# Recalibrated step costs, split semaphore-hop delays and a new selection rule in the list scheduler that sets per-engine instruction order and PSUM bank assignment

A Trainium2 kernel in raw Bass, reviewed for correctness before it was run.

## The reference

~~~python
import numpy as np
import jax
import jax.numpy as jnp
def _softmax(x, axis=-1):
    return jax.nn.softmax(x, axis=axis)
def _gelu(x):
    return jax.nn.gelu(x, approximate=True)
def _silu(x):
    return jax.nn.silu(x)
def _sigmoid(x):
    return jax.nn.sigmoid(x)
def _layernorm(x, axis=-1, eps=1e-05):
    m = jnp.mean(x, axis=axis, keepdims=True)
    v = jnp.var(x, axis=axis, keepdims=True)
    return (x - m) / jnp.sqrt(v + eps)
def _scatter_add(tgt, idx, src, axis=0):
    return tgt.at[idx].add(src)
def _segment_sum(src, seg, n):
    return jax.ops.segment_sum(src, seg, n)
kernel_name = 'mk_seq_preln_d1_jaxref_r8_70b0e6'
def setup_inputs(seed: int=0):
    np.random.seed(seed)
    _w = jnp.asarray
    def _L0_attn_setup():
        import jax, jax.numpy as jnp
        import numpy as np
        B, S, E = (2, 256, 256)
        H = 16
        D = E // H
        def _rope(x):
            s, d = (x.shape[1], x.shape[3])
            pos = jnp.arange(s, dtype=jnp.float32)[:, None]
            theta = jnp.repeat(-jnp.arange(0, d, 2, dtype=jnp.float32) / d, 2)
            theta = jnp.power(10000.0, theta)
            angles = pos * theta[None, :]
            cos = jnp.cos(angles)[None, :, None, :]
            sin = jnp.sin(angles)[None, :, None, :]
            x_shift = jnp.stack((-x[..., 1::2], x[..., ::2]), axis=-1).reshape(x.shape)
            return x * cos + x_shift * sin
        key = jax.random.key(seed)
        ks = jax.random.split(key, 9)
        sc = 1.0 / np.sqrt(E)
        return {'x': jax.random.normal(ks[0], (B, S, E), jnp.float32), 'Wq': jax.random.normal(ks[1], (E, E), jnp.float32) * sc, 'bq': jax.random.normal(ks[2], (E,), jnp.float32) * 0.01, 'Wk': jax.random.normal(ks[3], (E, E), jnp.float32) * sc, 'bk': jax.random.normal(ks[4], (E,), jnp.float32) * 0.01, 'Wv': jax.random.normal(ks[5], (E, E), jnp.float32) * sc, 'bv': jax.random.normal(ks[6], (E,), jnp.float32) * 0.01, 'Wo': jax.random.normal(ks[7], (E, E), jnp.float32) * sc, 'bo': jax.random.normal(ks[8], (E,), jnp.float32) * 0.01}
    _L0_attn_in = _L0_attn_setup()
    def _L0_ffn_setup():
        import jax, jax.numpy as jnp
        import numpy as np
        B, S, H, I = (1, 64, 256, 768)
        def _quantized_matmul(x, w, scale):
            wq = w.astype(jnp.float8_e4m3fn).astype(x.dtype)
            y = jnp.einsum('bsi,io->bso', x, wq)
            return y * scale
        key = jax.random.key(seed)
        ks = jax.random.split(key, 7)
        return {'x': jax.random.normal(ks[0], (B, S, H), dtype=jnp.float32), 'gate_w': jax.random.normal(ks[1], (H, I), dtype=jnp.float32) * 0.02, 'up_w': jax.random.normal(ks[2], (H, I), dtype=jnp.float32) * 0.02, 'down_w': jax.random.normal(ks[3], (I, H), dtype=jnp.float32) * 0.02, 'gate_scale': jax.random.uniform(ks[4], (I,), dtype=jnp.float32, minval=0.5, maxval=1.5), 'up_scale': jax.random.uniform(ks[5], (I,), dtype=jnp.float32, minval=0.5, maxval=1.5), 'down_scale': jax.random.uniform(ks[6], (H,), dtype=jnp.float32, minval=0.5, maxval=1.5)}
    _L0_ffn_in = _L0_ffn_setup()
    _d = {'L0_attn_x': _L0_attn_in['x'], 'L0_attn_Wq': _L0_attn_in['Wq'], 'L0_attn_bq': _L0_attn_in['bq'], 'L0_attn_Wk': _L0_attn_in['Wk'], 'L0_attn_bk': _L0_attn_in['bk'], 'L0_attn_Wv': _L0_attn_in['Wv'], 'L0_attn_bv': _L0_attn_in['bv'], 'L0_attn_Wo': _L0_attn_in['Wo'], 'L0_attn_bo': _L0_attn_in['bo'], 'L0_ffn_gate_w': _L0_ffn_in['gate_w'], 'L0_ffn_up_w': _L0_ffn_in['up_w'], 'L0_ffn_down_w': _L0_ffn_in['down_w'], 'L0_ffn_gate_scale': _L0_ffn_in['gate_scale'], 'L0_ffn_up_scale': _L0_ffn_in['up_scale'], 'L0_ffn_down_scale': _L0_ffn_in['down_scale']}
    _x0 = _d['L0_attn_x']
    _d['L0_attn_x'] = jax.random.normal(jax.random.fold_in(jax.random.key(seed), 1), (1, 1024, 256), dtype=_x0.dtype)
    del _x0
    return _d
def reference(L0_attn_x, L0_attn_Wq, L0_attn_bq, L0_attn_Wk, L0_attn_bk, L0_attn_Wv, L0_attn_bv, L0_attn_Wo, L0_attn_bo, L0_ffn_gate_w, L0_ffn_up_w, L0_ffn_down_w, L0_ffn_gate_scale, L0_ffn_up_scale, L0_ffn_down_scale):
    def _L0_attn_ref(x, Wq, bq, Wk, bk, Wv, bv, Wo, bo):
        import jax, jax.numpy as jnp
        import numpy as np
        B, S, E = (2, 256, 256)
        H = 16
        D = E // H
        def _rope(x):
            s, d = (x.shape[1], x.shape[3])
            pos = jnp.arange(s, dtype=jnp.float32)[:, None]
            theta = jnp.repeat(-jnp.arange(0, d, 2, dtype=jnp.float32) / d, 2)
            theta = jnp.power(10000.0, theta)
            angles = pos * theta[None, :]
            cos = jnp.cos(angles)[None, :, None, :]
            sin = jnp.sin(angles)[None, :, None, :]
            x_shift = jnp.stack((-x[..., 1::2], x[..., ::2]), axis=-1).reshape(x.shape)
            return x * cos + x_shift * sin
        b, s, e = x.shape
        xq = (jnp.einsum('bse,fe->bsf', x, Wq) + bq).reshape(b, s, H, D)
        xk = (jnp.einsum('bse,fe->bsf', x, Wk) + bk).reshape(b, s, H, D)
        xv = (jnp.einsum('bse,fe->bsf', x, Wv) + bv).reshape(b, s, H, D)
        xq = _rope(xq)
        xk = _rope(xk)
        scores = jnp.einsum('bqhd,bkhd->bhqk', xq, xk) / jnp.sqrt(jnp.float32(D))
        causal = jnp.triu(jnp.ones((s, s), bool), k=1)
        scores = jnp.where(causal[None, None], -jnp.inf, scores)
        attn = jax.nn.softmax(scores, axis=-1)
        out = jnp.einsum('bhqk,bkhd->bqhd', attn, xv).reshape(b, s, e)
        return jnp.einsum('bse,fe->bsf', out, Wo) + bo
    def _L0_ffn_ref(x, gate_w, up_w, down_w, gate_scale, up_scale, down_scale):
        import jax, jax.numpy as jnp
        import numpy as np
        B, S, H, I = (1, 64, 256, 768)
        def _quantized_matmul(x, w, scale):
            wq = w.astype(jnp.float8_e4m3fn).astype(x.dtype)
            y = jnp.einsum('bsi,io->bso', x, wq)
            return y * scale
        gate = jax.nn.silu(_quantized_matmul(x, gate_w, gate_scale))
        up = _quantized_matmul(x, up_w, up_scale)
        fuse = gate * up
        return _quantized_matmul(fuse, down_w, down_scale)
    x = L0_attn_x
    x = x + _L0_attn_ref(_layernorm(x, axis=-1), L0_attn_Wq, L0_attn_bq, L0_attn_Wk, L0_attn_bk, L0_attn_Wv, L0_attn_bv, L0_attn_Wo, L0_attn_bo)
    x = x + _L0_ffn_ref(_layernorm(x, axis=-1), L0_ffn_gate_w, L0_ffn_up_w, L0_ffn_down_w, L0_ffn_gate_scale, L0_ffn_up_scale, L0_ffn_down_scale)
    return x
_drawn_inputs = setup_inputs
def setup_inputs(seed=0):
    import zlib
    import numpy as np
    out = dict(_drawn_inputs(seed))
    spreads = {}
    factors = {'L0_attn_bq': 33.177,
     'L0_attn_bk': 31.291,
     'L0_attn_bv': 5.721,
     'L0_attn_bo': 5.959,
     'L0_ffn_gate_scale': 5.342,
     'L0_ffn_up_scale': 6.194,
     'L0_ffn_down_scale': 6.024}
    for name, (base, spread) in spreads.items():
        noise = np.random.default_rng([zlib.crc32(name.encode()), seed]).standard_normal(out[name].shape)
        drawn = base * np.exp(spread * noise) if base else spread * noise
        out[name] = jnp.asarray(drawn.astype(out[name].dtype))
    for name, factor in factors.items():
        out[name] = (out[name] * factor).astype(out[name].dtype)
    return out
~~~

## The kernel before

This version passed the check below.

Parts that the change does not touch are left out, as marked.

~~~python
import numpy as np
import concourse.bass as bass
from concourse import mybir
from concourse.alu_op_type import AluOpType as ALU
from contextlib import ExitStack
P = 128
class Plan:
    HOP = 170.0
    def __init__(self):
        self.steps, self.last = {}, {}
    def add(self, step, engine, ns, after=(), banks=0, keeps=False, frees=None, late=0.0):
        kind = step[0]
        after = [a for a in (*after, self.last.get(kind)) if a is not None]
        self.steps[step] = (engine, ns, after, banks, frees, late)
        self.last[kind] = step
    @staticmethod
    def choose(bank_free, banks, t):
        if banks == 2:
            pairs = [(max(t, bank_free[b][0], bank_free[b + 1][0]), b) for b in range(0, 8, 2)
                     if b in bank_free and b + 1 in bank_free]
            return [min(pairs)[1], min(pairs)[1] + 1] if pairs else None
        singles = [(max(t, bank_free[b][0]), b ^ 1 in bank_free, b) for b in bank_free]
        return [min(singles)[2]] if singles else None
    def solve(self):
        steps = self.steps
        behind, users = {}, {k: [] for k in steps}
        for k, (_, _, after, _, _, _) in steps.items():
            for a in after:
                users[a].append(k)
        todo = {k: len(v[2]) for k, v in steps.items()}
        topo = [k for k in steps if not todo[k]]
        for k in topo:
            for u in users[k]:
                todo[u] -= 1
                if not todo[u]:
                    topo.append(u)
        assert len(topo) == len(steps), "a circle of steps"
        for k in reversed(topo):
            behind[k] = steps[k][1] + steps[k][5] + max([behind[u] for u in users[k]], default=0.0)
        todo = {k: len(v[2]) for k, v in steps.items()}
        ready = {k for k in steps if not todo[k]}
        end, free_at = {}, {}
        bank_free = {b: (0.0, None) for b in range(8)}
        held = {}
        order, banks_of, former = {}, {}, {}
        while ready:
            best = None
            for k in ready:
                engine, ns, after, banks, frees, late = steps[k]
                t = free_at.get(engine, 0.0)
                for a in after:
                    hop = 0.0 if steps[a][0] == engine else self.HOP
                    t = max(t, end[a] + hop)
                if banks:
                    mine = self.choose(bank_free, banks, t)
                    if mine is None:
                        continue
                    t = max(t, max(bank_free[b][0] for b in mine))
                key = (t, -behind[k], str(k))
                if best is None or key < best[0]:
                    best = (key, k, t)
            assert best, "no step can start"
            _, k, t = best
            engine, ns, after, banks, frees, late = steps[k]
            ready.discard(k)
            if banks:
                mine = self.choose(bank_free, banks, t)
                former[k] = [bank_free.pop(b)[1] for b in mine]
                banks_of[k] = held[k] = mine
            order.setdefault(engine, []).append(k)
            free_at[engine] = t + ns
            end[k] = t + ns + late
            if frees is not None:
                for b in held.pop(frees):
                    bank_free[b] = (end[k] + self.HOP, k)
            for u in users[k]:
                todo[u] -= 1
                if not todo[u]:
                    ready.add(u)
        return order, banks_of, former, max(end.values())
def plan_steps(T, TC, NG, G, FK, C, units, pieces, exps, first_piece, first_exp, first_pv, weight_pieces):
    p = Plan()
    ROUND_AT = 60000.0
    U, NC = len(units), T // TC
    def at(kind, n, least=0):
        return (kind, n) if n >= least else None
    for t in range(T):
        p.add(("x_in", t), f"dma_x{t}", 2700.0 + 1500.0 * min(t, 4))
    for i in range(4):
        p.add(("w_in", i), f"dma_w{i}", 4300.0 + 1500.0 * i)
    for i in range(3):
        p.add(("turn_w", i), "tensor", 700.0, [("w_in", i)], banks=1)
        p.add(("w_copy", i), "scalar", 478.0, [("turn_w", i)], frees=("turn_w", i))
    p.add(("turn_w", 3), "tensor", 430.0, [("w_in", 3)], banks=1)
    p.add(("w_copy", 3), "scalar", 478.0, [("turn_w", 3), ("w_copy", 2)], frees=("turn_w", 3))
    for t in range(T):
        p.add(("stats", t), "vector", 550.0, [("x_in", t), at("xn", t - 2)])
        p.add(("power", t), "gpsimd", 464.0, [("stats", t)])
        p.add(("xn", t), "vector", 210.0, [("power", t), at("turn_xn", t - 4)])
        p.add(("bo", t), "gpsimd", 700.0, [("xn", t), at("bo", t - 1)])
        p.add(("turn_xn", t), "tensor", 220.0, [("xn", t)], banks=1)
        p.add(("xn_copy", t), "scalar", 264.0, [("turn_xn", t), at("qkv", t - 4)], frees=("turn_xn", t))
        p.add(("qkv", t), "tensor", 2600.0, [("xn_copy", t), ("w_copy", 2)], banks=2)
        p.add(("bias", t), "vector", 940.0, [("qkv", t), at("rope", t - 2)], frees=("qkv", t))
        p.add(("rope", t), "gpsimd", 2850.0, [("bias", t), at("rope_sum", t - 2)])
        p.add(("rope_sum", t), "vector", 600.0, [("rope", t), at("rest", t - 2)])
        p.add(("p1", t), "scalar", 520.0, [("rope_sum", t), at("place", t - 2)])
        p.add(("rest", t), "vector", 600.0, [("p1", t), at("p3", t - 2)])
        p.add(("p2", t), "scalar", 520.0, [("rest", t)])
        p.add(("p3", t), "gpsimd", 1113.0, [("p2", t)])
        p.add(("place", t), "vector", 1250.0, [("p3", t), at("turn_stack", 4 * (t - 2) + 3)])
        for b in range(4):
            n = 4 * t + b
            p.add(("turn_stack", n), "tensor", 450.0, [("place", t), at("turn_stack", n - 1)], banks=1)
            if b == 0:
                p.add(("stack_dve", t), "vector", 600.0, [("turn_stack", n)], frees=("turn_stack", n))
            else:
                p.add(("stack_act", 3 * t + b - 1), "scalar", 904.0, [("turn_stack", n), at("stack_act", 3 * t + b - 2)],
                      frees=("turn_stack", n))
    N = len(weight_pieces)
    p.add(("rounding_begins", 0), "clock", ROUND_AT)
    for n in range(N):
        p.add(("raw", n), "sync", 100.0, [at("rounded", n - 2), ("rounding_begins", 0)], late=2500.0)
        p.add(("exponent", n), "vector", 540.0, [("raw", n)])
        p.add(("round", n), "gpsimd", 1700.0, [("exponent", n)])
        p.add(("check", n), "vector", 270.0, [("round", n), at("rounded", n - 1)])
        p.add(("rounded", n), "gpsimd", 841.0, [("check", n)])
    for u, (c, g) in enumerate(units):
        last_stack = TC * (c + 1) - 1
        for m, (_, _, _, w, _) in enumerate(pieces[u]):
            n = first_piece[u] + m
            p.add(("max", u, m), "tensor", w / 2.4 + 3.0,
                  [("stack_act", 3 * last_stack + 2), ("stack_dve", last_stack), flat(pieces, first_piece, n - 1, "max"),
                   flat(pieces, first_piece, n - 2, "taken")], banks=1)
            p.add(("taken", u, m), "vector", w / 0.96 + 70.0, [("max", u, m)], frees=("max", u, m))
        p.add(("neg", u), "vector", 450.0, [("taken", u, len(pieces[u]) - 1), at("shift", u - 2)])
        p.add(("shift", u), "tensor", 150.0, [("neg", u)], banks=1)
        p.add(("shift_copy", u), "scalar", 478.0, [("shift", u), at("shift_in", u - 2)], frees=("shift", u))
        p.add(("shift_in", u), "sync", 200.0, [("shift_copy", u)], late=2300.0)
        for m, (j, pair, q0) in enumerate(exps[u]):
            e, n = first_exp[u] + m, first_pv[u] + j
            p.add(("score", u, m), "tensor", 2 * (C - q0) / 2.4 + 6.0,
                  [("shift_in", u), ("stack_act", 3 * T - 1), ("stack_dve", T - 1), flat(exps, first_exp, e - 1, "score"),
                   flat(exps, first_exp, e - 2, "exp")], banks=2)
            p.add(("exp", u, m), "scalar", 2 * (C - q0) / 1.2 + 190.0,
                  [("score", u, m), flat([e[::2] for e in exps], first_pv, n - 2, "pv")], frees=("score", u, m))
            if pair == 1:
                if j >= TC * c:
                    p.add(("mask", u, j), "gpsimd", 594.0, [("exp", u, m)])
                p.add(("pv", u, j), "tensor", 940.0 * (C - q0) / C,
                      [("exp", u, m), ("mask", u, j) if j >= TC * c else None, ("o_copy", u - 1) if u and j == 0 else None],
                      banks=1 if j == 0 else 0)
        p.add(("o_copy", u), "scalar", 478.0, [("pv", u, exps[u][-1][0]), at("turn_o", u - 2)], frees=("pv", u, 0))
        p.add(("turn_o", u), "tensor", 440.0, [("o_copy", u)], banks=1)
        p.add(("norm", u), "vector", 550.0, [("turn_o", u), at("norm", u - 1)], frees=("turn_o", u))
    for t in range(T):
        c = t // TC
        p.add(("turn_attn", t), "tensor", 220.0, [("norm", NG * (c + 1) - 1)], banks=1)
        p.add(("attn_copy", t), "scalar", 264.0, [("turn_attn", t), at("project", t - 2)], frees=("turn_attn", t))
        p.add(("project", t), "tensor", 880.0, [("attn_copy", t), ("w_copy", 3)], banks=1)
        p.add(("resid", t), "vector", 335.0, [("project", t), ("bo", T - 1)], frees=("project", t))
        p.add(("stats2", t), "vector", 550.0, [("resid", t), at("xn2", t - 2)])
        p.add(("power2", t), "gpsimd", 464.0, [("stats2", t)])
        p.add(("xn2", t), "vector", 210.0, [("power2", t), at("turn_xn2", t - 2)])
        p.add(("turn_xn2", t), "tensor", 220.0, [("xn2", t)], banks=1)
        free = [("gate_up", FK * c - 1)] if c else []
        p.add(("xh", t), "scalar", 264.0, [("turn_xn2", t)] + free)
        p.add(("xl", t), "vector", 335.0, [("xh", t)], frees=("turn_xn2", t))
    for n in range(FK * NC):
        c, it = divmod(n, FK)
        p.add(("gate_up", n), "tensor", 1730.0, [("xl", TC * (c + 1) - 1), ("rounded", N - 1), at("fuse", n - 2)], banks=2)
        p.add(("tanh", n), "scalar", 571.0, [("gate_up", n), at("fuse", n - 2)])
        p.add(("fuse", n), "vector", 1300.0, [("tanh", n), at("fl", n - 2)], frees=("gate_up", n))
        p.add(("fh", n), "scalar", 520.0, [("fuse", n), at("down", n - 2)])
        p.add(("fl", n), "gpsimd", 1225.0, [("fh", n)])
        p.add(("down", n), "tensor", 900.0, [("fl", n), at("scaled", 2 * c - 1) if it == 0 else None],
              banks=2 if it == 0 else 0)
    for c in range(NC):
        for b in range(2):
            k = 2 * c + b
            p.add(("scaled", k), "vector", 600.0, [("down", FK * (c + 1) - 1), at("out", k - 2)],
                  frees=("down", FK * c) if b else None)
            p.add(("out", k), "gpsimd", 1225.0, [("scaled", k), at("store", k - 2)])
            p.add(("store", k), "sync", 100.0, [("out", k)], late=2300.0)
    return p.solve()
def flat(lists, first, n, kind):
    if n < 0:
        return None
    u = max(i for i in range(len(lists)) if first[i] <= n)
    if kind == "pv":
        return (kind, u, n - first[u])
    return (kind, u, n - first[u])
def build(nc, x, Wq, bq, Wk, bk, Wv, bv, Wo, bo, gate_w, up_w, down_w, gate_scale, up_scale,
          down_scale, cos_t, sin_t, causal, ident, out):
    fp32, bf16, fp32r, i32 = mybir.dt.float32, mybir.dt.bfloat16, mybir.dt.float32r, mybir.dt.int32
    ACT = mybir.ActivationFunctionType
    AX = mybir.AxisListType
    S, E = x.shape[1], x.shape[2]
    H, D = 16, 16
    F = gate_w.shape[1]
    T = S // P
    EK = E // P
    FK = F // P
    C = 512
    NC = S // C
    TC = C // P
    G = 4
    NG = H // G
    SCALE = 1.0 / float(np.sqrt(D))
    STACK = 6 * D
    ROWS = STACK + 2
    X_LOADS = [(0, 1), (1, 2), (2, 4), (4, T)]
    Q_SLOTS = [(0, 1, 3), (3, 1, 2), (5, 1, 1)]
    K_SLOTS = [(1, 2, 3), (0, 4, 2), (2, 1, 1)]
    units = [(c, g) for c in range(NC) for g in range(NG)]
    pieces = []
    for c, g in units:
        pieces.append([])
        for t in range(TC * c, TC * c + TC):
            for h in range(G):
                for k0 in range(0, (t + 1) * P, C):
                    w = min(C, (t + 1) * P - k0)
                    pieces[-1].append((h, t, k0, w, k0 + w == (t + 1) * P))
    exps = [[(j, pair, max(0, (j - TC * c) * P)) for j in range(TC * (c + 1)) for pair in range(2)]
            for c, g in units]
    first_piece = [sum(len(p) for p in pieces[:u]) for u in range(len(units) + 1)]
    first_exp = [sum(len(e) for e in exps[:u]) for u in range(len(units) + 1)]
    first_pv = [n // 2 for n in first_exp]
    WP = 384
# ... lines 230 to 232 left out
    weight_pieces += [(2, kt, 0) for kt in range(0, FK)]
    order, banks_of, former, _ = plan_steps(T, TC, NG, G, FK, C, units, pieces, exps,
                                            first_piece, first_exp, first_pv, weight_pieces)
    ctx = ExitStack()
    with ctx:
        def sb(name, shape, dt=fp32, scope=ctx):
            return scope.enter_context(nc.sbuf_tensor(name, shape, dt))
        def sem(name):
            return ctx.enter_context(nc.semaphore(name))
# ... lines 242 to 267 left out
        max_junk = sb("max_junk", [P, 2, C], bf16)
        stats = sb("stats", [P, 2, 6])
        mean_var = sb("mean_var", [P, 2, 2])
        var_eps = sb("var_eps", [P, 2, 1])
        rstd = sb("rstd", [P, 2, 1])
        stats2 = sb("stats2", [P, 2, 6])
        mean_var2 = sb("mean_var2", [P, 2, 2])
        var_eps2 = sb("var_eps2", [P, 2, 1])
# ... lines 276 to 278 left out
        early = ExitStack()
        def sa(name, shape, dt=fp32):
            return sb(name, shape, dt, early)
        w_in = sa("w_in", [P, 4, EK, E])
# ... lines 283 to 285 left out
        sin_sb = sa("sin_sb", [P, T, D])
        xn = sa("xn", [P, 4, E])
        xn_t = sa("xn_t", [P, 4, EK, P])
        qk = sa("qk", [P, 2, 2 * E])
# ... lines 290 to 298 left out
        attn_t = sb("attn_t", [P, 2, EK, P])
        xn2 = sb("xn2", [P, 2, E])
        xh = sb("xh", [P, EK, C], fp32r)
        xl = sb("xl", [P, EK, C], fp32r)
        tanh_sb = sb("tanh_sb", [P, 2, C])
        gated = sb("gated", [P, 2, C])
        fuse = sb("fuse", [P, 2, C])
        fh = sb("fh", [P, 2, C], fp32r)
        fl = sb("fl", [P, 2, C], fp32r)
        scaled = sb("scaled", [P, 2, 2, E])
        out_sb = sb("out_sb", [P, 2, 2, E])
        ps = ctx.enter_context(nc.psum_tensor("ps", [P, 8, C], fp32))
        x_in = [sem(f"x_in{n}") for n in range(len(X_LOADS))]
        qkv_w_in = [sem(f"qkv_w_in{i}") for i in range(3)]
        wo_in, bias_in, rope_in = sem("wo_in"), sem("bias_in"), sem("rope_in")
        ident_in, mask_in, scale_in, bo_in, ones_in = (sem("ident_in"), sem("mask_in"), sem("scale_in"),
                                                       sem("bo_in"), sem("ones_in"))
        raw_in = [sem(f"raw_in{i}") for i in range(2)]
        shift_in = [sem(f"shift_in{u}") for u in range(len(units))]
        stored = [sem(f"stored{k}") for k in range(2 * NC)]
        half_set, ones_set, v_pads_set, ident_ready = (sem("half_set"), sem("ones_set"), sem("v_pads_set"),
# ... lines 320 to 344 left out
        w_dst = [w_gate, w_up, w_down]
        piece_width = [min(WP, w_dst[m].shape[2] - c0) for m, _, c0 in weight_pieces]
        @block.sync
        def _(sp):
            for n, (t0, t1) in enumerate(X_LOADS):
                sp.dma_start(x_sb[:, t0:t1, :], x[0, t0 * P:t1 * P, :].rearrange("(t p) e -> p t e", p=P)
                             ).then_inc(x_in[n], 16)
                if n < 3:
                    sp.dma_start(w_in[:, n, :, :], (Wq, Wk, Wv)[n].rearrange("(b p) e -> p b e", p=P)
# ... lines 354 to 357 left out
            sp.dma_start(k_stack[STACK:ROWS, :, :],
                         ones_row[:, :].unsqueeze(1).to_broadcast([2, H, S])).then_inc(ones_in, 16)
            for step in order["sync"]:
                kind, n = step
                if kind == "raw":
                    m, kt, c0 = weight_pieces[n]
                    if n >= 2:
# ... lines 365 to 379 left out
            for s in stored:
                sp.wait_ge(s, 16)
        @block.gpsimd
        def _(pool):
            nc.gpsimd.memset(minus_half[:, :], -0.5).then_inc(half_set, 1)
            pool.wait_ge(half_set, 1)
            nc.gpsimd.memset(ones_row[:, :], 1.0).then_inc(ones_set, 1)
            pool.wait_ge(ones_set, 1)
            for step in order["gpsimd"]:
                kind, n = step[:2]
                if kind == "power":
                    pool.wait_ge(var_ready, n + 1)
                    nc.gpsimd.tensor_tensor(rstd[:, n % 2, :], var_eps[:, n % 2, :], minus_half[:, :],
                                            ALU.pow).then_inc(rstd_ready, 1)
                elif kind == "bo":
                    if n == 0:
                        pool.wait_ge(bo_in, 16)
                    pool.wait_ge(xn_ready, n + 1)
                    nc.gpsimd.tensor_tensor(x_sb[:, n, :], x_sb[:, n, :], bo_bc[:, :], ALU.add).then_inc(bo_added, 1)
                elif kind == "rope":
                    if n == 0:
                        pool.wait_ge(rope_in, 32)
# ... lines 402 to 406 left out
                    s = sin_sb[:, n, :].rearrange("p (i two) -> p i two", two=2)
                    nc.gpsimd.tensor_tensor(qk_cos[:, n % 2, :].rearrange("p (h d) -> p h d", d=D),
                                            qk[:, n % 2, :].rearrange("p (h d) -> p h d", d=D),
                                            cos_sb[:, n, :].unsqueeze(1).to_broadcast([P, 2 * H, D]), ALU.mult)
                    for a in range(2):
                        last = nc.gpsimd.tensor_tensor(o[:, :, :, a], v[:, :, :, 1 - a],
                                                       s[:, :, a].unsqueeze(1).to_broadcast([P, 2 * H, D // 2]), ALU.mult)
                    last.then_inc(rope_mul, 1)
                elif kind == "p3":
                    pool.wait_ge(p2_ready, n + 1)
                    if n >= 2:
                        pool.wait_ge(placed, n - 1)
                    nc.gpsimd.tensor_tensor(part[2][:, n % 2, :], rest[:, n % 2, :], part[1][:, n % 2, :],
                                            ALU.subtract).then_inc(p3_ready, 1)
                elif kind == "round":
                    raw, e = w_raw[:, n % 2, 0:piece_width[n]], w_exp[:, n % 2, 0:piece_width[n]]
                    pool.wait_ge(exponent_ready, n + 1)
                    nc.gpsimd.tensor_tensor(raw, raw, e, ALU.add).then_inc(piece_cut, 1)
                    pool.wait_ge(piece_cut, 2 * n + 1)
                    nc.gpsimd.tensor_tensor(raw, raw, e, ALU.subtract).then_inc(piece_cut, 1)
                elif kind == "rounded":
                    m, kt, c0 = weight_pieces[n]
                    w = piece_width[n]
                    pool.wait_ge(piece_checked, n + 1)
                    nc.gpsimd.tensor_tensor(w_dst[m][:, kt, c0:c0 + w], w_raw[:, n % 2, 0:w], w_chk[:, 0:w],
                                            ALU.add).then_inc(piece_rounded, 1)
                elif kind == "mask":
                    u, j = step[1:]
                    c, g = units[u]
                    i = j - TC * c
                    k = first_pv[u] + j
                    pool.wait_ge(exp_done, 2 * (k + 1))
                    block_ = probs[:, k % 2, :, i * P:(i + 1) * P]
                    nc.gpsimd.affine_select(out=block_, in_=block_, compare_op=ALU.is_ge, fill=0.0, base=0,
                                            pattern=[[0, G], [1, P]], channel_multiplier=-1).then_inc(masked, 1)
                elif kind == "power2":
                    pool.wait_ge(var2_ready, n + 1)
                    nc.gpsimd.tensor_tensor(rstd2[:, n % 2, :], var_eps2[:, n % 2, :], minus_half[:, :],
                                            ALU.pow).then_inc(rstd2_ready, 1)
                elif kind == "fl":
                    pool.wait_ge(fh_ready, n + 1)
                    nc.gpsimd.tensor_tensor(fl[:, n % 2, :], fuse[:, n % 2, :], fh[:, n % 2, :].bitcast(fp32),
                                            ALU.subtract).then_inc(fl_ready, 1)
                elif kind == "out":
                    pool.wait_ge(scaled_done, n + 1)
                    if n >= 2:
                        pool.wait_ge(stored[n - 2], 16)
                    nc.gpsimd.tensor_tensor(out_sb[:, n % 2, :, :], scaled[:, n % 2, :, :],
                                            x_sb[:, 2 * n:2 * n + 2, :], ALU.add).then_inc(out_ready, 1)
        @block.scalar
        def _(act):
            act.dma_start(ident_sb[:, :], ident).then_inc(ident_in, 16)
            for i, b in enumerate((bq, bk, bv)):
# ... lines 460 to 462 left out
            act.dma_start(sin_sb[:, :, :], sin_t.rearrange("(t p) d -> p t d", p=P)).then_inc(rope_in, 16)
            act.dma_start(bo_bc[:, :], bo.rearrange("(a n) -> a n", a=1).to_broadcast([P, E])).then_inc(bo_in, 16)
            act.dma_start(down_bc[:, :], down_scale.rearrange("(a n) -> a n", a=1).to_broadcast([P, E])).then_inc(scale_in, 16)
            act.dma_start(gate_col[:, :], gate_scale.rearrange("(a p) -> p a", p=P),
# ... lines 467 to 470 left out
            nc.scalar.copy(ident_bf[:, :], ident_sb[:, :]).then_inc(ident_ready, 1)
            for step in order["scalar"]:
                kind, n = step[:2]
                if kind == "w_copy":
                    act.wait_ge(w_turned, n + 1)
                    dst = w_t[:, :, n * E:(n + 1) * E] if n < 3 else wo_t[:, :, :]
                    nc.scalar.copy(dst, ps[:, banks_of["turn_w", n][0], :].rearrange("p (k f) -> p k f", k=EK)
                                   ).then_inc(w_copied, 1)
                elif kind == "xn_copy":
# ... lines 480 to 482 left out
                    nc.scalar.copy(xn_t[:, n % 4, :, :],
                                   ps[:, banks_of["turn_xn", n][0], 0:EK * P].rearrange("p (k s) -> p k s", k=EK)
                                   ).then_inc(xn_copied, 1)
                elif kind == "p1":
# ... lines 487 to 493 left out
                elif kind == "stack_act":
# ... lines 495 to 497 left out
                    nc.scalar.copy((q_stack, k_stack)[b // 2][0:STACK, 8 * (b % 2):8 * (b % 2) + 8, t * P:(t + 1) * P],
                                   ps[0:STACK, bank, :].bitcast(bf16).rearrange("p (h s) -> p h s", h=8)
                                   ).then_inc(stack_act, 1)
                elif kind == "exp":
                    u, m = step[1:]
                    j, pair, q0 = exps[u][m]
                    k = first_pv[u] + j
                    b0, b1 = banks_of["score", u, m]
                    act.wait_ge(scored, first_exp[u] + m + 1)
                    if k >= 2:
                        act.wait_ge(pv_done, k - 1)
                    nc.scalar.activation(probs[:, k % 2, 2 * pair:2 * pair + 2, q0:C],
                                         ps[:, b0:b1 + 1:b1 - b0, q0:C], ACT.Exp, scale=SCALE).then_inc(exp_done, 1)
                elif kind == "shift_copy":
                    act.wait_ge(shift_turned, n + 1)
                    if n >= 2:
                        act.wait_ge(shift_in[n - 2], 32)
                    nc.scalar.copy(max_rows[:, n % 2, :],
                                   ps[0:2 * G, banks_of["shift", n][0], 0:C // 2].bitcast(bf16)).then_inc(shift_copied, 1)
                elif kind == "o_copy":
                    act.wait_ge(pv_done, first_pv[n + 1])
# ... lines 519 to 528 left out
                elif kind == "xh":
                    c, i = divmod(n, TC)
                    act.wait_ge(xn2_turned, n + 1)
                    if c >= 1 and i == 0:
                        act.wait_ge(gu_done, FK * c)
                    nc.scalar.copy(xh[:, :, i * P:(i + 1) * P],
                                   ps[:, banks_of["turn_xn2", n][0], 0:EK * P].rearrange("p (k s) -> p k s", k=EK)
                                   ).then_inc(xh_ready, 1)
                elif kind == "tanh":
                    it = n % FK
                    act.wait_ge(gu_done, n + 1)
                    if n >= 2:
                        act.wait_ge(fuse_done, n - 1)
                    nc.scalar.activation(tanh_sb[:, n % 2, :], ps[:, banks_of["gate_up", n][0], :], ACT.Tanh,
                                         scale=half_gate[:, it:it + 1]).then_inc(tanh_done, 1)
                elif kind == "fh":
                    act.wait_ge(fuse_done, n + 1)
                    if n >= 2:
                        act.wait_ge(down_done, n - 1)
                    nc.scalar.copy(fh[:, n % 2, :], fuse[:, n % 2, :]).then_inc(fh_ready, 1)
        @block.vector
        def _(dve):
            n_steps = [0]
            def then_wait(ins):
                n_steps[0] += 1
                ins.then_inc(dve_step, 1)
                dve.wait_ge(dve_step, n_steps[0])
            nc.vector.memset(v_ones[:, :, :, D + 1:32], 0.0)
            nc.vector.memset(v_ones[:, :, :, D:D + 1], 1.0).then_inc(v_pads_set, 1)
            for step in order["vector"]:
                kind, n = step[:2]
                if kind == "stats":
                    dve.wait_ge(x_in[[t1 > n for _, t1 in X_LOADS].index(True)], 16)
                    i = n % 2
                    then_wait(nc.vector.bn_stats(stats[:, i, :], x_sb[:, n, :]))
                    then_wait(nc.vector.bn_aggr(mean_var[:, i, :], stats[:, i, :]))
                    nc.vector.tensor_scalar(var_eps[:, i, :], mean_var[:, i, 1:2], 1e-5, None, ALU.add).then_inc(var_ready, 1)
                elif kind == "xn":
                    dve.wait_ge(rstd_ready, n + 1)
                    if n >= 4:
                        dve.wait_ge(xn_turned, n - 3)
                    nc.vector.tensor_scalar(xn[:, n % 4, :], x_sb[:, n, :], mean_var[:, n % 2, 0:1], rstd[:, n % 2, :],
                                            ALU.subtract, ALU.mult).then_inc(xn_ready, 1)
                elif kind == "bias":
                    b0, b1 = banks_of["qkv", n]
                    if n == 0:
# ... lines 575 to 579 left out
                    nc.vector.tensor_tensor(v_ones[:, n, :, 0:D], ps[:, b1, 0:E].rearrange("p (h d) -> p h d", d=D),
                                            bias_bc[:, 2 * E:3 * E].rearrange("p (h d) -> p h d", d=D), ALU.add).then_inc(v_biased, 1)
                elif kind == "rope_sum":
                    dve.wait_ge(rope_mul, n + 1)
                    if n >= 2:
# ... lines 585 to 593 left out
                elif kind == "place":
# ... lines 595 to 598 left out
                    for side, slots in enumerate((Q_SLOTS, K_SLOTS)):
                        for p, (first, step_, count) in enumerate(slots):
                            dst = stacked[:, i, side * H:(side + 1) * H, first:first + step_ * (count - 1) + 1:step_, :]
                            src = part[p][:, i, side * E:(side + 1) * E].rearrange("p (h d) -> p h d", d=D)
                            last = nc.vector.tensor_copy(dst, src.unsqueeze(2).to_broadcast([P, H, count, D]))
                    last.then_inc(placed, 1)
                elif kind == "stack_dve":
                    dve.wait_ge(stack_turned, 4 * n + 1)
                    nc.vector.tensor_copy(q_stack[0:STACK, 0:8, n * P:(n + 1) * P],
                                          ps[0:STACK, banks_of["turn_stack", 4 * n][0], :].bitcast(bf16)
                                          .rearrange("p (h s) -> p h s", h=8)).then_inc(stack_dve, 1)
                elif kind == "exponent":
                    w = piece_width[n]
                    dve.wait_ge(raw_in[n % 2], 16 * (n // 2 + 1))
                    then_wait(nc.vector.tensor_scalar(w_exp[:, n % 2, 0:w].bitcast(i32), w_raw[:, n % 2, 0:w].bitcast(i32),
                                                      0x7F800000, None, ALU.bitwise_and))
                    nc.vector.tensor_scalar(w_exp[:, n % 2, 0:w], w_exp[:, n % 2, 0:w], 2.0 ** -6, 1.5 * 2.0 ** 20,
                                            ALU.max, ALU.mult).then_inc(exponent_ready, 1)
                elif kind == "check":
                    w = piece_width[n]
                    dve.wait_ge(piece_cut, 2 * (n + 1))
                    if n >= 1:
                        dve.wait_ge(piece_rounded, n)
                    nc.vector.tensor_scalar(w_chk[:, 0:w], w_raw[:, n % 2, 0:w], float(np.finfo(np.float32).max) / 464.0,
                                            0.0, ALU.mult, ALU.mult).then_inc(piece_checked, 1)
                elif kind == "taken":
                    u, m = step[1:]
                    h, t, k0, w, diagonal = pieces[u][m]
                    k = first_piece[u] + m
# ... lines 628 to 640 left out
                elif kind == "neg":
# ... lines 642 to 644 left out
                    if c >= 1:
                        then_wait(nc.vector.tensor_tensor(max_all[:, i, :], maxes[:, i, 0, :], maxes[:, i, 1, :], ALU.max))
                        top = max_all[:, i, :]
                    if n >= 2:
                        dve.wait_ge(shift_turned, n - 1)
                    top = top.rearrange("p (t h) -> p t h", h=G)
                    then_wait(nc.vector.tensor_scalar(neg_max[:, i, :, 0, :], top, -1.0, None, ALU.mult))
                    nc.vector.scalar_tensor_tensor(neg_max[:, i, :, 1, :], top, -1.0, neg_max[:, i, :, 0, :],
                                                   ALU.mult, ALU.subtract).then_inc(neg_ready, 1)
# ... lines 654 to 667 left out
                elif kind == "stats2":
                    i = n % 2
                    dve.wait_ge(resid_done, n + 1)
                    then_wait(nc.vector.bn_stats(stats2[:, i, :], x_sb[:, n, :]))
                    then_wait(nc.vector.bn_aggr(mean_var2[:, i, :], stats2[:, i, :]))
                    nc.vector.tensor_scalar(var_eps2[:, i, :], mean_var2[:, i, 1:2], 1e-5, None, ALU.add).then_inc(var2_ready, 1)
                elif kind == "xn2":
                    dve.wait_ge(rstd2_ready, n + 1)
# ... lines 676 to 705 left out
                if step == ("bias", 0):
                    dve.wait_ge(scale_in, 48)
                    then_wait(nc.vector.tensor_scalar(half_gate[:, :], gate_col[:, :], 0.5, None, ALU.mult))
        @block.tensor
        def _(pe):
            empties = {"w_copy": w_copied, "xn_copy": xn_copied, "bias": v_biased, "stack_dve": stack_dve,
                       "stack_act": stack_act, "shift_copy": shift_copied, "o_copy": o_copied, "norm": normed,
                       "attn_copy": attn_copied, "resid": resid_done, "xl": xl_ready, "fuse": fuse_done,
                       "scaled": scaled_done}
            def emptied(step):
                if step[0] == "taken":
                    return max_taken, first_piece[step[1]] + step[2] + 1
# ... lines 718 to 720 left out
            for step in order["tensor"]:
# ... lines 722 to 726 left out
                if kind == "turn_w":
                    if n == 0:
                        pe.wait_ge(ident_in, 16)
                    pe.wait_ge(qkv_w_in[n] if n < 3 else wo_in, 16)
                    for k in range(EK):
                        for b in range(EK):
# ... lines 733 to 833 left out
                elif kind == "gate_up":
# ... lines 835 to 838 left out
                    if n == 0:
                        pe.wait_ge(piece_rounded, len(weight_pieces))
                    if n >= 2:
                        pe.wait_ge(fuse_done, n - 1)
# ... lines 843 to 860 left out
_INS = ['L0_attn_x', 'L0_attn_Wq', 'L0_attn_bq', 'L0_attn_Wk', 'L0_attn_bk', 'L0_attn_Wv', 'L0_attn_bv',
        'L0_attn_Wo', 'L0_attn_bo', 'L0_ffn_gate_w', 'L0_ffn_up_w', 'L0_ffn_down_w', 'L0_ffn_gate_scale',
        'L0_ffn_up_scale', 'L0_ffn_down_scale']
def _constants():
    S, D, C = 1024, 16, 512
# ... lines 866 to 873 left out
def kernel(**inputs):
# ... lines 875 to 878 left out
    for name, a in [(n, inputs[n]) for n in _INS] + list(_constants().items()):
        a = np.ascontiguousarray(a)
        arrays[f"in_{name}_dram"] = a
        args.append(nc.dram_tensor(f"in_{name}_dram", a.shape, mybir.dt.from_np(a.dtype), kind="ExternalInput").ap())
    out = nc.dram_tensor("out_0_dram", (1, 1024, 256), mybir.dt.float32, kind="ExternalOutput").ap()
# ... lines 884 to 887 left out
~~~

## The change

The build-time planner should predict engine timing more closely, so the instruction orders it emits fit the machine better. Step durations are corrected, and a hop into the tensor engine is charged 290 ns while other hops are charged 200 ns. Selection now finds the earliest step that can start, gathers rivals on the same engine within a `PATIENCE` window, and takes the one with the most work behind it plus a `FAVOUR` bonus. Both tables are empty here, so the rule stays earliest-start-first with ties broken by remaining path.

~~~diff
--- before.py
+++ after.py
@@ -3,12 +3,15 @@
 from concourse import mybir
 from concourse.alu_op_type import AluOpType as ALU
 from contextlib import ExitStack
 P = 128
+PATIENCE = {}
+FAVOUR = {}
 class Plan:
-    HOP = 170.0
-    def __init__(self):
+    HOP, HOP_TO_PE = 200.0, 290.0
+    def __init__(self, patience, favour):
         self.steps, self.last = {}, {}
+        self.patience, self.favour = patience, favour
     def add(self, step, engine, ns, after=(), banks=0, keeps=False, frees=None, late=0.0):
         kind = step[0]
         after = [a for a in (*after, self.last.get(kind)) if a is not None]
         self.steps[step] = (engine, ns, after, banks, frees, late)
@@ -43,25 +46,27 @@
         bank_free = {b: (0.0, None) for b in range(8)}
         held = {}
         order, banks_of, former = {}, {}, {}
         while ready:
-            best = None
+            starts = {}
             for k in ready:
                 engine, ns, after, banks, frees, late = steps[k]
                 t = free_at.get(engine, 0.0)
                 for a in after:
-                    hop = 0.0 if steps[a][0] == engine else self.HOP
+                    hop = 0.0 if steps[a][0] == engine else self.HOP_TO_PE if engine == "tensor" else self.HOP
                     t = max(t, end[a] + hop)
                 if banks:
                     mine = self.choose(bank_free, banks, t)
                     if mine is None:
                         continue
                     t = max(t, max(bank_free[b][0] for b in mine))
-                key = (t, -behind[k], str(k))
-                if best is None or key < best[0]:
-                    best = (key, k, t)
-            assert best, "no step can start"
-            _, k, t = best
+                starts[k] = t
+            assert starts, "no step can start"
+            first = min(starts, key=lambda k: (starts[k], str(k)))
+            rivals = [k for k in starts if steps[k][0] == steps[first][0]
+                      and starts[k] <= starts[first] + self.patience.get(steps[k][0], 0.0)]
+            k = max(rivals, key=lambda k: (behind[k] + self.favour.get(k[0], 0.0), -starts[k], str(k)))
+            t = starts[k]
             engine, ns, after, banks, frees, late = steps[k]
             ready.discard(k)
             if banks:
                 mine = self.choose(bank_free, banks, t)
@@ -78,9 +83,9 @@
                 if not todo[u]:
                     ready.add(u)
         return order, banks_of, former, max(end.values())
 def plan_steps(T, TC, NG, G, FK, C, units, pieces, exps, first_piece, first_exp, first_pv, weight_pieces):
-    p = Plan()
+    p = Plan(PATIENCE, FAVOUR)
     ROUND_AT = 60000.0
     U, NC = len(units), T // TC
     def at(kind, n, least=0):
         return (kind, n) if n >= least else None
@@ -93,17 +98,17 @@
         p.add(("w_copy", i), "scalar", 478.0, [("turn_w", i)], frees=("turn_w", i))
     p.add(("turn_w", 3), "tensor", 430.0, [("w_in", 3)], banks=1)
     p.add(("w_copy", 3), "scalar", 478.0, [("turn_w", 3), ("w_copy", 2)], frees=("turn_w", 3))
     for t in range(T):
-        p.add(("stats", t), "vector", 550.0, [("x_in", t), at("xn", t - 2)])
+        p.add(("stats", t), "vector", 735.0, [("x_in", t), at("xn", t - 2)])
         p.add(("power", t), "gpsimd", 464.0, [("stats", t)])
-        p.add(("xn", t), "vector", 210.0, [("power", t), at("turn_xn", t - 4)])
-        p.add(("bo", t), "gpsimd", 700.0, [("xn", t), at("bo", t - 1)])
+        p.add(("xn", t), "vector", 323.0, [("power", t), at("turn_xn", t - 4)])
+        p.add(("bo", t), "gpsimd", 687.0, [("xn", t), at("bo", t - 1)])
         p.add(("turn_xn", t), "tensor", 220.0, [("xn", t)], banks=1)
         p.add(("xn_copy", t), "scalar", 264.0, [("turn_xn", t), at("qkv", t - 4)], frees=("turn_xn", t))
         p.add(("qkv", t), "tensor", 2600.0, [("xn_copy", t), ("w_copy", 2)], banks=2)
         p.add(("bias", t), "vector", 940.0, [("qkv", t), at("rope", t - 2)], frees=("qkv", t))
-        p.add(("rope", t), "gpsimd", 2850.0, [("bias", t), at("rope_sum", t - 2)])
+        p.add(("rope", t), "gpsimd", 2830.0, [("bias", t), at("rope_sum", t - 2)])
         p.add(("rope_sum", t), "vector", 600.0, [("rope", t), at("rest", t - 2)])
         p.add(("p1", t), "scalar", 520.0, [("rope_sum", t), at("place", t - 2)])
         p.add(("rest", t), "vector", 600.0, [("p1", t), at("p3", t - 2)])
         p.add(("p2", t), "scalar", 520.0, [("rest", t)])
@@ -120,11 +125,11 @@
     N = len(weight_pieces)
     p.add(("rounding_begins", 0), "clock", ROUND_AT)
     for n in range(N):
         p.add(("raw", n), "sync", 100.0, [at("rounded", n - 2), ("rounding_begins", 0)], late=2500.0)
-        p.add(("exponent", n), "vector", 540.0, [("raw", n)])
-        p.add(("round", n), "gpsimd", 1700.0, [("exponent", n)])
-        p.add(("check", n), "vector", 270.0, [("round", n), at("rounded", n - 1)])
+        p.add(("exponent", n), "vector", 610.0, [("raw", n)])
+        p.add(("round", n), "gpsimd", 1780.0, [("exponent", n)])
+        p.add(("check", n), "vector", 240.0, [("round", n), at("rounded", n - 1)])
         p.add(("rounded", n), "gpsimd", 841.0, [("check", n)])
     for u, (c, g) in enumerate(units):
         last_stack = TC * (c + 1) - 1
         for m, (_, _, _, w, _) in enumerate(pieces[u]):
@@ -132,46 +137,46 @@
             p.add(("max", u, m), "tensor", w / 2.4 + 3.0,
                   [("stack_act", 3 * last_stack + 2), ("stack_dve", last_stack), flat(pieces, first_piece, n - 1, "max"),
                    flat(pieces, first_piece, n - 2, "taken")], banks=1)
             p.add(("taken", u, m), "vector", w / 0.96 + 70.0, [("max", u, m)], frees=("max", u, m))
-        p.add(("neg", u), "vector", 450.0, [("taken", u, len(pieces[u]) - 1), at("shift", u - 2)])
+        p.add(("neg", u), "vector", 520.0, [("taken", u, len(pieces[u]) - 1), at("shift", u - 2)])
         p.add(("shift", u), "tensor", 150.0, [("neg", u)], banks=1)
         p.add(("shift_copy", u), "scalar", 478.0, [("shift", u), at("shift_in", u - 2)], frees=("shift", u))
         p.add(("shift_in", u), "sync", 200.0, [("shift_copy", u)], late=2300.0)
         for m, (j, pair, q0) in enumerate(exps[u]):
             e, n = first_exp[u] + m, first_pv[u] + j
             p.add(("score", u, m), "tensor", 2 * (C - q0) / 2.4 + 6.0,
                   [("shift_in", u), ("stack_act", 3 * T - 1), ("stack_dve", T - 1), flat(exps, first_exp, e - 1, "score"),
                    flat(exps, first_exp, e - 2, "exp")], banks=2)
-            p.add(("exp", u, m), "scalar", 2 * (C - q0) / 1.2 + 190.0,
+            p.add(("exp", u, m), "scalar", 2 * (C - q0) / 1.2 + 51.0,
                   [("score", u, m), flat([e[::2] for e in exps], first_pv, n - 2, "pv")], frees=("score", u, m))
             if pair == 1:
                 if j >= TC * c:
-                    p.add(("mask", u, j), "gpsimd", 594.0, [("exp", u, m)])
+                    p.add(("mask", u, j), "gpsimd", 600.0, [("exp", u, m)])
                 p.add(("pv", u, j), "tensor", 940.0 * (C - q0) / C,
                       [("exp", u, m), ("mask", u, j) if j >= TC * c else None, ("o_copy", u - 1) if u and j == 0 else None],
                       banks=1 if j == 0 else 0)
         p.add(("o_copy", u), "scalar", 478.0, [("pv", u, exps[u][-1][0]), at("turn_o", u - 2)], frees=("pv", u, 0))
         p.add(("turn_o", u), "tensor", 440.0, [("o_copy", u)], banks=1)
-        p.add(("norm", u), "vector", 550.0, [("turn_o", u), at("norm", u - 1)], frees=("turn_o", u))
+        p.add(("norm", u), "vector", 630.0, [("turn_o", u), at("norm", u - 1)], frees=("turn_o", u))
     for t in range(T):
         c = t // TC
         p.add(("turn_attn", t), "tensor", 220.0, [("norm", NG * (c + 1) - 1)], banks=1)
         p.add(("attn_copy", t), "scalar", 264.0, [("turn_attn", t), at("project", t - 2)], frees=("turn_attn", t))
         p.add(("project", t), "tensor", 880.0, [("attn_copy", t), ("w_copy", 3)], banks=1)
         p.add(("resid", t), "vector", 335.0, [("project", t), ("bo", T - 1)], frees=("project", t))
-        p.add(("stats2", t), "vector", 550.0, [("resid", t), at("xn2", t - 2)])
+        p.add(("stats2", t), "vector", 860.0, [("resid", t), at("xn2", t - 2)])
         p.add(("power2", t), "gpsimd", 464.0, [("stats2", t)])
-        p.add(("xn2", t), "vector", 210.0, [("power2", t), at("turn_xn2", t - 2)])
+        p.add(("xn2", t), "vector", 323.0, [("power2", t), at("turn_xn2", t - 2)])
         p.add(("turn_xn2", t), "tensor", 220.0, [("xn2", t)], banks=1)
         free = [("gate_up", FK * c - 1)] if c else []
         p.add(("xh", t), "scalar", 264.0, [("turn_xn2", t)] + free)
         p.add(("xl", t), "vector", 335.0, [("xh", t)], frees=("turn_xn2", t))
     for n in range(FK * NC):
         c, it = divmod(n, FK)
         p.add(("gate_up", n), "tensor", 1730.0, [("xl", TC * (c + 1) - 1), ("rounded", N - 1), at("fuse", n - 2)], banks=2)
         p.add(("tanh", n), "scalar", 571.0, [("gate_up", n), at("fuse", n - 2)])
-        p.add(("fuse", n), "vector", 1300.0, [("tanh", n), at("fl", n - 2)], frees=("gate_up", n))
+        p.add(("fuse", n), "vector", 1395.0, [("tanh", n), at("fl", n - 2)], frees=("gate_up", n))
         p.add(("fh", n), "scalar", 520.0, [("fuse", n), at("down", n - 2)])
         p.add(("fl", n), "gpsimd", 1225.0, [("fh", n)])
         p.add(("down", n), "tensor", 900.0, [("fl", n), at("scaled", 2 * c - 1) if it == 0 else None],
               banks=2 if it == 0 else 0)
~~~

## The check

The check is the build for the chip, then a run in the instruction-level simulator with its race detector on. The run must end, and the outputs must be finite and agree with the reference within bounds. The ways it can end:

A. it passes
B. a data race: two accesses to the same memory (SBUF, PSUM or DRAM) that nothing orders, a PSUM bank conflict among them
C. a semaphore race: a wait that different increments can meet, or an increment or clear that is not ordered with a wait and can change what the wait sees
D. deadlock or hang: instructions wait on each other for ever, whether the build finds the cycle, the simulator stops, or the run times out
E. NaN or inf turns up in an output or on the way
F. wrong values: finite, but they differ from the reference by more than the check allows
G. a read of memory that was never written or still holds another tile's data, or an access out of bounds
H. the build refuses the kernel: no space, an operand or instruction that the hardware rules do not allow, or a check of the builder such as low-precision accumulation
I. the chip stops the program with an error

## The review, before the run

No emitted instruction, shape, dtype or wait is edited. What can change is `order`, `banks_of` and `former`. The question is whether any order the planner may now emit breaks something the waits do not enforce.

**Selection rule.** With both tables empty, `rivals` holds only steps on `first`'s engine with the same start, and `max` takes the largest `behind`. `t = starts[k]` already includes the bank wait. The second `choose(bank_free, banks, t)` can therefore only return banks free by `t`, as before. Safe.

**Semaphore counts.** `add` still chains each step to `self.last[kind]`, so every kind stays in index order. Waits such as `rstd_ready, n + 1`, `piece_cut, 2 * (n + 1)` and `exp_done, 2 * (k + 1)` keep their meaning.

**Deadlock on the chip.** Each engine's order comes from one topological walk. The visible waits between planned steps are plan edges or are implied by them:
- `placed, n - 1` in `p3` follows from p1(t) after place(t-2).
- `stored[n - 2]` in `out` is an edge, and so is `shift_in[n - 2], 32` in `shift_copy`.
- `gu_done, FK * c` in `xh` is an edge.

**PSUM banks.** A bank leaves `bank_free` until its freeing step, and the PE waits on that step through `former` and `emptied`. Two-reader banks are serialised: `xl` follows `xh`, and `fuse` follows `tanh`. The Trainium skill's page "PSUM — Partial Sum Buffer" makes any two engines on one bank and quadrant a collision; exclusive ownership prevents that.

**Planner running out of banks.**
- Four `qkv` steps could hold all eight banks. However, bias(7) needs rope(5), rope_sum(3), rest(1) and p1(1), and none of these needs a bank.
- In the mixed phase, two `score` and two `gate_up` steps could hold everything while `pv(u, 0)` and `down(0)` wait. That requires gate_up(5) to be placed before down(0), although down(0) is ready earlier.
- On the tie, down(0) has about 14.4 µs of distinguishing path behind it against about 13.7 µs. A pair freed by `exp` reaches down(0) at +200 ns, while the next score needs +290 ns. Unlikely, but it would trip the "no step can start" assertion.
- turn_xn2(4..7) hold singles until gate_up(5). By estimate those gate_ups finish well before norm(7).

**One-time waits.** The identity load is awaited in turn_w(0), and turn_xn also uses it.
- New plan: turn_w(0) starts at 4300+290=4590. turn_xn(0) is ready at 2700+200+735+200+464+200+323+290=5112.
- The order holds, with more margin than before (4470 against 4604).

**Rotating buffers.** These reuses are carried by edges:
- `xn`, `xn_t`, `qk`, `part`, `rest`, `stacked` and `probs`.
- `fuse`, `fh`, `fl`, `scaled`, `out_sb` and `max_rows`.
- `w_raw` and `w_exp`, through raw(n) after rounded(n-2). The single `w_chk` is guarded by `piece_rounded, n`.

**Early-scope memory reused late.** The tensors in `early` appear to share space with `attn_t`, `xh` and the rest. Score steps wait for all T tiles of stack copies, and that chain is downstream of all the early elementwise work. turn_w(3) reads `w_in` long before turn_attn(0). Part of this code is elided.

**Least trusted place.** `maxes[:, i, ...]` appears double-buffered by unit, and no plan edge puts taken(u+2) after neg(u). Both run on the vector engine, and only the emitted order puts `neg(u)` first.
- On ties a `taken` beats `neg`, since it has the longer path behind it.
- After taken n-1 ends, taken n+1 is ready 290 + w/2.4 + 200 ns later, which is 546 to 706 ns. Taken n lasts 203 to 603 ns.
- The engine therefore has a gap after at most two takens, or three where a narrow one follows a wide one, unless another step with a longer path is ready, and `neg` starts in that gap.
- Starving neg(0) through unit 1 needs about eight such fillers. About seven preprocessing steps remain by then, with latency holes between them.
- At the old 170 ns hop, wide takens ran back to back (556 < 603), so the new numbers make this safer.

**Numerics.** Accumulation order inside each group is fixed by index, so values do not move.

Chances: A 0.87, B 0.03, C 0.01, D 0.03, E 0.01, F 0.02, G 0.01, H 0.02, I 0.00.

Forecast: A

## The result

The version failed with a data race.

~~~text
RaceCondition: Single-core race (core 0)
READ(maxes) without proper synchronization with prior op WRITE(maxes) which is DVE instruction #190, but this READ is only synchronized with DVE instructions through #188.
Prior Instruction I-1282 : DVE TENSOR_TENSOR_REDUCE_ADD_MAX wait:S[max_scored]>=34 out=[dt.bfloat16@max_junk_set+512:[[1024, 128], [1, 128]], dt.float32@maxes_set+1:[[64, 128], [1, 1]]] in=[dt.float32@ps_set+512:[[4096, 128], [1, 128]], dt.float32@causal_sb_set+384:[[512, 128], [1, 128]], -300000000000000000000000000000000000000, 1] isa_opcode=174 verify=True op_name=TENSOR_TENSOR_REDUCE_ADD_MAX rd1_en=True subdim=0 shape=CustomDveShape.TTSS imm2=0.0 row=1 perf_max=0 stateful=False 
Current Instruction I-1286 : DVE TensorScalarPtr wait:S[max_taken]>=16 out=[dt.bfloat16@neg_max_set:[[64, 128], [8, 4], [1, 4]]] in=[dt.float32@maxes_set:[[64, 128], [1, 16]], -1] op0=AluOpType.mult reverse0=False op1=AluOpType.bypass reverse1=False apply_transpose=False is_tensor_scalar_addr=False is_scalar_tensor_tensor=False is_tensor_tensor_scan=False negate_second_output=False  update:S[dve_step]++1
~~~

## The repair

A later version passed the same check. Against the failing version:

~~~diff
--- before.py
+++ after.py
@@ -81,20 +81,20 @@
             for u in users[k]:
                 todo[u] -= 1
                 if not todo[u]:
                     ready.add(u)
         return order, banks_of, former, max(end.values())
 def plan_steps(T, TC, NG, G, FK, C, units, pieces, exps, first_piece, first_exp, first_pv, weight_pieces):
     p = Plan(PATIENCE, FAVOUR)
     ROUND_AT = 60000.0
     U, NC = len(units), T // TC
-    def at(kind, n, least=0):
-        return (kind, n) if n >= least else None
+    def at(kind, n):
+        return (kind, n) if n >= 0 else None
     for t in range(T):
         p.add(("x_in", t), f"dma_x{t}", 2700.0 + 1500.0 * min(t, 4))
     for i in range(4):
         p.add(("w_in", i), f"dma_w{i}", 4300.0 + 1500.0 * i)
     for i in range(3):
         p.add(("turn_w", i), "tensor", 700.0, [("w_in", i)], banks=1)
         p.add(("w_copy", i), "scalar", 478.0, [("turn_w", i)], frees=("turn_w", i))
     p.add(("turn_w", 3), "tensor", 430.0, [("w_in", 3)], banks=1)
     p.add(("w_copy", 3), "scalar", 478.0, [("turn_w", 3), ("w_copy", 2)], frees=("turn_w", 3))
@@ -131,19 +131,19 @@
         p.add(("check", n), "vector", 240.0, [("round", n), at("rounded", n - 1)])
         p.add(("rounded", n), "gpsimd", 841.0, [("check", n)])
     for u, (c, g) in enumerate(units):
         last_stack = TC * (c + 1) - 1
         for m, (_, _, _, w, _) in enumerate(pieces[u]):
             n = first_piece[u] + m
             p.add(("max", u, m), "tensor", w / 2.4 + 3.0,
                   [("stack_act", 3 * last_stack + 2), ("stack_dve", last_stack), flat(pieces, first_piece, n - 1, "max"),
                    flat(pieces, first_piece, n - 2, "taken")], banks=1)
-            p.add(("taken", u, m), "vector", w / 0.96 + 70.0, [("max", u, m)], frees=("max", u, m))
+            p.add(("taken", u, m), "vector", w / 0.96 + 70.0, [("max", u, m), at("neg", u - 2)], frees=("max", u, m))
         p.add(("neg", u), "vector", 520.0, [("taken", u, len(pieces[u]) - 1), at("shift", u - 2)])
         p.add(("shift", u), "tensor", 150.0, [("neg", u)], banks=1)
         p.add(("shift_copy", u), "scalar", 478.0, [("shift", u), at("shift_in", u - 2)], frees=("shift", u))
         p.add(("shift_in", u), "sync", 200.0, [("shift_copy", u)], late=2300.0)
         for m, (j, pair, q0) in enumerate(exps[u]):
             e, n = first_exp[u] + m, first_pv[u] + j
             p.add(("score", u, m), "tensor", 2 * (C - q0) / 2.4 + 6.0,
                   [("shift_in", u), ("stack_act", 3 * T - 1), ("stack_dve", T - 1), flat(exps, first_exp, e - 1, "score"),
                    flat(exps, first_exp, e - 2, "exp")], banks=2)
~~~

## Which parts matter

Each of these was run through the same check:

- only the part of the repair at lines 90 to 91 (from `def at(kind, n, least=0):`) of the failing version: failed with a data race, as before
- only the part of the repair at lines 140 to 140 (from `p.add(("taken", u, m), "vector", w / 0.96 + 70.0, [("max", u, m)], fre`) of the failing version: passed the check

## Why

The plan has no edge that puts `taken(u+2, m)` after `neg(u)`, although both use the same half of `maxes`. `neg` reads `maxes[:, i, 0, :]`, and in the tool's message its operand is `dt.float32@maxes_set:[[64, 128], [1, 16]]`. Each partition row is 64 floats, so units alternate between two slots of 32, and units 0 and 2 share slot 0.

The numbers in the message identify the two steps. For `c = 0` each unit has 16 pieces: four tiles, four heads and one piece of at most 512 columns each. So `first_piece` is 0, 16, 32, 48 for the first units. The reader waits for `S[max_taken]>=16`, which is the end of unit 0, so it is `neg(0)`. The earlier writer waits for `S[max_scored]>=34`. If that wait is `k + 1`, then `k` is 33, which is 32 + 1, or `taken(2, 1)`. Its output `maxes_set+1` is column 1 of slot 0. Its 128 columns fit tile 0, head 1, the second piece of a unit.

The emitted vector order therefore ran all of unit 1 and at least two pieces of unit 2 before `neg(0)`. The wait for 16 was met long before, so it does not cover piece 33. The read is synchronised only through DVE instruction #188, and the write is #190.

The planner was free to emit that order. `max(n)` depends on `taken(n - 2)` and `taken` on its own `max`. `neg(u)` depends on unit u's last `taken`, on `shift(u - 2)` and on the earlier `neg`. When starts tie, the step with the larger `behind` goes first. From `taken(1, 0)`, the remaining chain of takens alone is about 3 × 6.45 µs plus 4 × 16.1 µs, about 84 µs, with unit 7's exponentials still to follow. From `neg(0)` the chain of all exponentials is about 66 µs plus a few microseconds of shift work. Takens therefore win ties against `neg(0)`. The remaining preprocessing of tiles 4 to 7 also leads to those takens or to all the scores, so it can win as well.

The version before had the same missing edge and passed, so its order happened to keep `neg` early enough. The change altered costs, hops and the selection rule, and the new order exposed the gap. Which of those alterations moved `neg(0)` was not run separately.

The line that repairs it is `[("max", u, m), at("neg", u - 2)]` on `taken`. It forbids the planner to place any taken of unit u before `neg(u - 2)` on the same engine. That part alone passed the check. It is a cure, because the slot can no longer be overwritten before it is read. Adding a semaphore wait to `neg(0)` in the failing order might have quieted the checker (not run), but unit 0 would still have read unit 2's maxima.

Dropping the `least` argument of `at` has nothing to do with the fault. That part alone failed with a data race as before, and no visible call passes `least`.

The evidence does not settle which vector steps filled the gaps between takens, nor what the instructions between I-1282 and I-1286 are.

## On a chip

Yes, the order itself is wrong: even with strict in-order execution, `neg(0)` would take unit 2's maximum for at least one column of unit 0, and the Trainium skill's page "VectorE: DVE Perf Modes" adds that same-engine read-after-write without a semaphore can read stale data. How far the output would move is not shown; by the code the shift appears to be common to a whole softmax row, so it may cancel unless an exponential overflows or underflows.

## The review in hindsight

The review found the faulty place and its mechanism: "no plan edge puts taken(u+2) after neg(u). Both run on the vector engine, and only the emitted order puts `neg(u)` first." It also saw that a `taken` beats `neg` on ties. It then gave B 0.03 and forecast A.

The step that went wrong is "Starving neg(0) through unit 1 needs about eight such fillers. About seven preprocessing steps remain by then, with latency holes between them." The eight appears to come from unit 1's sixteen takens with a gap after every two; the seven is given without a derivation. The plan gives each tile seven vector steps from `stats` to `stack_dve`, and tiles 4 to 7 are not needed by the maxima of `c = 0`, so up to 28 such steps can overlap units 0 to 2. How many remain depends on a timeline that was not traced.

The next inference, "so the new numbers make this safer", rested on one gap between wide takens. It did not carry over the review's own condition two bullets earlier: another ready step with a longer path can fill such a gap.

The review had checked the other rotating buffers by their edges and accepted this one by timing. The change under review alters that timing, so the missing edge should have carried most of the weight.

## What to carry to other kernels

A plan that passes without such a path passes by its timing estimates, so a change of durations or tie rules alone can break it. List the slots with their depth and look for the reuse edge or path of each; do not accept a gap argument in its place. When such an order is wrong, repair the order: a wait alone would leave the overwritten data overwritten.
